# A change to a kernel

A Trainium2 kernel in raw Bass. Each change is traced through the code before it is run; then its result is given, and at the end why.

## The inputs

From the reference program:

~~~python
kernel_name = 'mk_conv_seq_d2_conv_nchw64_r2_2a6a9c'
~~~

The reference program's inputs, by name, type and shape:

~~~text
x: float32 [8, 32, 128, 128]
L0_conv_conv_w: float32 [72, 32]
L0_conv_bn_gamma: float32 [72]
L0_conv_bn_beta: float32 [72]
L0_conv_bn_mean: float32 [72]
L0_conv_bn_var: float32 [72]
L0_conv_lamb_l: float32 [32]
L0_conv_lamb_h: float32 [32]
L0_conv_inside_all: float32 [32, 1, 1]
L1_conv_w1: float32 [32, 32, 20, 20]
~~~

## The kernel

This version passes the check below. Parts that the changes do not touch are left out, as marked.

~~~python
from contextlib import ExitStack
import numpy as np
import concourse.bass as bass
from concourse import mybir
N, C, H = 8, 32, 128
MODES = 20
GROUPS, TAPS = 8, 9
J, Q, S = 4, 3, 2
PHI = 6
B10 = 10
SLOTS = 16
KINDS = 32
FRQ = S * PHI
PLANE = FRQ * B10
NINT, NCOL, NROW = 2 * PLANE, 2 * FRQ * 8, S * 2 * 4 * B10
NCOEF = NINT + NCOL + NROW
NT = TAPS + 2
NTG = GROUPS * TAPS
NLOG = NTG + 2
TERMS = 6
BLURRED = 5
NCOLS = N + N - BLURRED
GRP = PHI * B10
HALF = 33
NW = 2 * HALF
NF = MODES + 1
TRIPLES = 12
BPAD = 32
REACH = 4
O_TW = 0
O_LH = O_TW + 2 * NW
O_TURN = O_LH + 3 * H
NINV = O_TURN + S * Q * C
O_BT = 4 * PLANE
O_ONE = 0
# ... lines 36 to 38 left out
O_SEL = O_M3 + C
NTAP = O_SEL + 128
P_L, P_H, P_IN = 0, C, 2 * C
P_GAMMA = 3 * C
P_BETA, P_MEAN, P_VAR = P_GAMMA + 1, P_GAMMA + 2, P_GAMMA + 3
NPAR = P_GAMMA + 4
def frequency(s, j, q):
    a = min(Q * j + q, MODES // 2)
    return a if s == 0 else (MODES - a) % MODES
def column(s, b):
    return b if s == 0 else (MODES - b) % MODES
def channel(p):
    m, hs, g, k = p // 16, p // 8 % 2, p // 4 % 2, p % 4
    return 16 * m + 8 * hs + 2 * k + g
# ... lines 53 to 55 left out
def blur_matrix(n):
    k = gaussian()
    m = np.zeros((n, n))
    for o in range(n):
        for i in range(2 * REACH + 1):
            m[o, min(max(o + i - REACH, 0), n - 1)] += k[i]
    return m
def forward_tables():
    th = 2 * np.pi / H
# ... lines 65 to 70 left out
        for at in (0, 14):
# ... lines 72 to 94 left out
    rows = np.zeros((4, NT, S, 2, 2, 2, B10))
    basis = np.zeros((4, 4, S, PHI, B10))
    for cl in range(4):
# ... lines 98 to 131 left out
    coef = np.concatenate([a_part, b_part[[1, 0, 3, 2]]], 2)
    basis = np.repeat(basis.reshape(4, 4 * PLANE), C, axis=0)
    basis = np.concatenate([basis, np.tile(blur_matrix(N).T.reshape(1, -1), (128, 1))], 1)
    return lt.reshape(H, 128), t2, coef, basis
def inverse_table():
    th = 2 * np.pi / H
    h = np.arange(H)
    kept = np.concatenate([np.arange(HALF), np.arange(H - HALF, H)])
    tw = np.zeros((2, 2, BPAD, H))
    for row in range(MODES + 1):
        b = row % MODES
        tw[0, 0, row], tw[0, 1, row] = np.cos(th * h * b), -np.sin(th * h * (b + 1))
        tw[1, 0, row], tw[1, 1, row] = -np.sin(th * h * b), -np.cos(th * h * (b + 1))
    rows = blur_matrix(H)
    tw = (tw.reshape(128, H) @ rows.T)[:, kept] * (0.5 / (H * H))
    tw[:, HALF] = 0
# ... lines 148 to 176 left out
def hartley_conv_kernel(nc, x, lt_in, t2_in, coef_in, basis_in, inv_in, tap_in, params, conv_wt, mix_w, out):
    fp32 = mybir.dt.float32
    ALU = mybir.AluOpType
    ACT = mybir.ActivationFunctionType
    AX = mybir.AxisListType
    HC = C // 2
    def view(ap, *dims):
        return bass.AP(tensor=ap.tensor, offset=ap.offset, ap=[ap.ap[0], *[list(d) for d in dims]])
    ctx = ExitStack()
    with ctx:
        def sb(name, shape):
            return ctx.enter_context(nc.sbuf_tensor(name, shape, fp32))
        def sem(name):
            return ctx.enter_context(nc.semaphore(name))
        RING = 3
        x_ring = sb("x_ring", [H, RING, HC, 2, H])
        k_lt = sb("k_lt", [H, 128])
        k_t2 = sb("k_t2", [H, 4, S, 64])
# ... lines 195 to 197 left out
        k_tap = sb("k_tap", [NLOG, NTAP])
        par = sb("par", [NLOG, NPAR])
# ... lines 200 to 207 left out
        taps_by_c = sb("taps_by_c", [NLOG, C])
        kb = sb("kb", [128, C])
        row_coef = sb("row_coef", [128, NROW])
# ... lines 211 to 218 left out
        eo = sb("eo", [128, GRP, 3, N])
        eo_raw = sb("eo_raw", [128, N - BLURRED, GRP, 3])
        idle = sb("idle", [128, 256])
        mixin = sb("mixin", [128, GRP, 3, 4, NCOLS])
        mixed = sb("mixed", [Q * C, 2, S, 2, NCOLS, BPAD])
        modes = sb("modes", [128, 2, (HC + 2) * NF + 1])
        cols = sb("cols", [128, 2, TRIPLES, NW])
        rows = sb("rows", [128, 2, C // 2, 2, H])
        ps = ctx.enter_context(nc.psum_tensor("ps", [128, 8, 512], fp32))
        lt_here, t2_here, taps_here, coef_here, inv_here = map(
            sem, ("lt_here", "t2_here", "taps_here", "coef_here", "inv_here"))
# ... lines 230 to 232 left out
        s1_done, y_done, s2_done, d_done = map(sem, ("s1_done", "y_done", "s2_done", "d_done"))
        logit_done, tanh_done, taps_done, sel_done, kb_done, coef_done = map(
            sem, ("logit_done", "tanh_done", "taps_done", "sel_done", "kb_done", "coef_done"))
        row_coef_done, row_step, row_done, col_step, terms_done, xht_done = map(
            sem, ("row_coef_done", "row_step", "row_done", "col_step", "terms_done", "xht_done"))
        spread_done, acc_done, eo_done = map(
            sem, ("spread_done", "acc_done", "eo_done"))
        raw_done = [sem(f"raw_done{i}") for i in range(N - BLURRED)]
        placed_pool = sem("placed_pool")
        zeroed, placed_act, placed_dve, mix_done, mixed_act, mixed_dve, shares_done = map(
            sem, ("zeroed", "placed_act", "placed_dve", "mix_done", "mixed_act", "mixed_dve", "shares_done"))
        gaps_zero, turned, modes_act, modes_dve, t_done, cols_act, cols_dve = map(
            sem, ("gaps_zero", "turned", "modes_act", "modes_dve", "t_done", "cols_act", "cols_dve"))
        f_done, rows_act, rows_dve = map(sem, ("f_done", "rows_act", "rows_dve"))
        out_done = [sem(f"out_done{i}") for i in range(2)]
        B_S2, B_COEF = 4, 6
        LOGIT, SELECT, QFN = 16, 400, 256
        B_TURN, B_T, B_F, B_MIX = 1, 3, (5, 6, 7), 4
        def inv(offset, *dims):
            return view(k_inv[:, offset:offset + 1], *dims)
        block = ctx.enter_context(nc.Block())
        CHUNKS = [(s, r, 6 if s == 0 else 5) for s in range(3) for r in range(2)]
        PLACED = (1, 1, 2, 2, 3, 3)
        ROUND = 3
        SHARES = {n: sum(1 for m in range(BLURRED, N) if blur_matrix(N)[n, m]) for n in range(N)}
        def shares_until(n):
            return sum(SHARES[i] for i in range(n + 1))
        @block.sync
        def _(sp):
            by_pair = x.rearrange("n (k g) h w -> n k (g h w)", g=2).rearrange("n k (q e) -> n q k e", e=2 * H)
            def load(n, hs):
                u = n % RING
                if n >= RING:
                    sp.wait_ge(s1_done, (n - RING) * 2 + hs + 1)
                for m in range(2):
                    k = slice(8 * m + 4 * hs, 8 * m + 4 * hs + 4)
                    sp.dma_start(x_ring[:, u, k, :, :].rearrange("q k r w -> q k (r w)"),
                                 by_pair[n, :, k, :]).then_inc(x_here[u][hs], 16)
            sp.dma_start(k_lt[:, :], lt_in).then_inc(lt_here, 16)
            load(0, 0)
            load(0, 1)
            sp.dma_start(k_t2[:, :, :, :].rearrange("p a s k -> p (a s k)"), t2_in).then_inc(t2_here, 16)
            load(1, 0)
            sp.dma_start(par[:, :], params).then_inc(taps_here, 16)
            sp.dma_start(conv_sb[:, :], conv_wt).then_inc(taps_here, 16)
            sp.dma_start(k_tap[:, :], tap_in).then_inc(taps_here, 16)
            load(1, 1)
            load(2, 0)
            for quad in range(4):
                sp.dma_start(k_coef[32 * quad:32 * quad + NT, :], coef_in[quad]).then_inc(coef_here, 16)
            sp.dma_start(k_basis[:, :], basis_in).then_inc(coef_here, 16)
            load(2, 1)
            for n in range(3, N):
# ... lines 286 to 304 left out
        def _(pe):
            mm = nc.tensor.matmul
            def keep_busy(count, bank=0):
                for _ in range(count):
                    mm(ps[:, bank, 0:256], idle[:, 0:128], idle[:, :], start=True, stop=True)
            def stage1(n, hs, r):
                u = n % RING
                if r == 0:
                    pe.wait_ge(x_here[u][hs], 32 * (n // RING) + 32)
                    if n >= 1:
                        pe.wait_ge(y_done, 2 * n - 1 + hs)
                for m in range(2):
                    for g in range(2):
                        k = 8 * m + 4 * hs
                        last = mm(ps[64 * m:64 * m + 64, 2 * hs + g, :], k_lt[64 * g:64 * g + 64, 64 * r:64 * r + 64],
                                  x_ring[64 * g:64 * g + 64, u, k:k + 4, r, :], start=(r == 0), stop=(r == 1))
                if r == 1:
                    last.then_inc(s1_done, 1)
# ... lines 323 to 345 left out
                   start=True, stop=True).then_inc(logit_done, 1)
            def select(n):
                pe.wait_ge(taps_done, n + 1)
                if n >= 1:
                    pe.wait_ge(terms_done, n)
                    pe.wait_ge(row_coef_done, n)
                mm(ps[:, B_COEF + 1, SELECT:SELECT + C], k_tap[:, O_SEL:], taps_by_c[:, :],
                   start=True, stop=True).then_inc(sel_done, 1)
            def coefficients(n):
                if n == 0:
                    pe.wait_ge(coef_here, 80)
                pe.wait_ge(kb_done, n + 1)
                if n >= 1:
                    pe.wait_ge(terms_done, n)
                    pe.wait_ge(row_coef_done, n)
                for cl in range(4):
                    mm(ps[32 * cl:32 * cl + 32, B_COEF, 0:NINT], kb[32 * cl:32 * cl + NT, :],
                       k_coef[32 * cl:32 * cl + NT, 0:NINT], start=True, stop=True)
                for cl in range(4):
                    r = 32 * (cl ^ 1)
                    last = mm(ps[32 * cl:32 * cl + 32, B_COEF + 1, 0:NCOL + NROW], kb[r:r + NT, :],
                              k_coef[r:r + NT, NINT:], start=True, stop=True)
                last.then_inc(coef_done, 1)
            pe.wait_ge(idle_ready, 1)
            keep_busy(4)
            pe.wait_ge(lt_here, 16)
            for n in range(N):
                if n in (1, 2):
                    keep_busy(3 - n, B_COEF + 1)
                stage1(n, 0, 0)
                if n >= 2:
                    select(n - 2)
# ... lines 378 to 394 left out
            pe.wait_ge(inv_here, 16)
            pe.wait_ge(terms_done, N)
            keep_busy(4)
            for half in weights_here:
                pe.wait_ge(half, 16)
            pe.wait_ge(zeroed, 2)
            pe.wait_ge(placed_act, 1)
            pe.wait_ge(placed_dve, 1)
            pe.wait_ge(placed_pool, 1)
            for hi in range(2):
                for bh in range(2):
                    for b in range(5 * bh, 5 * bh + 5):
                        for q in range(Q):
                            at = (b % 5) * 8 * NCOLS
                            grp = (hi * Q + q) * B10 + b
                            for s in range(S):
                                last = mm(ps[q * C:(q + 1) * C, B_MIX + 2 * hi + bh, at:at + 8 * NCOLS],
                                          w_sb[:, s * GRP + grp, :], mixin[:, grp, 1 - s:3 - s, :, :],
                                          start=(s == 0), stop=(s == 1))
                    last.then_inc(mix_done, 1)
            def turn(n):
                if n >= 2:
                    pe.wait_ge(modes_act, n - 1)
                    pe.wait_ge(modes_dve, n - 1)
                if SHARES[n]:
                    pe.wait_ge(shares_done, shares_until(n))
                for j in (0, 2, 1, 3):
                    if n == 0 and j < 2:
                        pe.wait_ge(mixed_act, j + 1)
                        pe.wait_ge(mixed_dve, j + 1)
                    for s in range(S):
                        here = [q for q in range(Q) if (Q * j + q <= MODES // 2 if s == 0
                                                        else 0 < Q * j + q < MODES // 2)]
                        a = Q * j + here[0] if s == 0 else MODES - (Q * j + here[-1])
                        first = here[0] if s == 0 else Q - 1 - here[-1]
                        size = len(here) * HC
                        for quad in range(4):
                            slot = a + quad % 2
                            at = O_TURN + (s * Q + first) * C + quad // 2 * HC
                            last = mm(ps[32 * quad:32 * quad + 32, B_TURN + n % 2, slot * HC:slot * HC + size],
                                      mixed[:, j % 2, s, j // 2, n, :],
                                      view(k_inv[0:Q * C, at:at + 1], (C, len(here)), (1, HC)),
                                      start=True, stop=True)
                last.then_inc(turned, 1)
            def await_modes(n):
                pe.wait_ge(modes_act, n + 1)
                pe.wait_ge(modes_dve, n + 1)
                if n >= 1:
                    pe.wait_ge(cols_act, n)
                    pe.wait_ge(cols_dve, n)
            def to_columns(n, u):
                for t in range(TRIPLES // 2):
# ... lines 447 to 456 left out
            def to_rows(n, u, part, next_columns=False):
                if part == 0:
                    pe.wait_ge(cols_act, n + 1)
                    pe.wait_ge(cols_dve, n + 1)
                for k in range(3 * part, 3 * part + 3):
                    s, r, nt = CHUNKS[k]
                    if k >= 3:
                        pe.wait_ge(rows_dve if k % 2 == 0 else rows_act, n * ROUND + PLACED[k - 3])
                    elif n >= 1:
                        pe.wait_ge(rows_dve if k % 2 == 0 else rows_act, (n - 1) * ROUND + PLACED[k + 3])
                    if k == 2 and next_columns:
                        await_modes(n + 1)
                    for g in range(2):
                        last = mm(ps[64 * g:64 * g + 64, B_F[k % 3], 0:nt * NW],
                                  inv(O_LH + s * H + r * H // 2, (1, H // 2)),
                                  cols[:, u, 6 * g:6 * g + nt, :], start=True, stop=True)
                    last.then_inc(f_done, 1)
            pe.wait_ge(gaps_zero, 1)
            turn(0)
            turn(1)
            await_modes(0)
# ... lines 478 to 482 left out
                if n + 2 < N:
                    turn(n + 2)
                to_rows(n, n % 2, 1)
        def place_modes(copy, half, n):
            part = slice(64 * half, 64 * half + 64)
            return copy(view(modes[part, n % 2, 0:1], (NF, HC), (1, NF)),
                        view(ps[part, B_TURN + n % 2, 0:1], (1, HC), (HC, NF)))
        def place_rows(copy, k, u):
            s, r, nt = CHUNKS[k]
            return copy(view(rows[:, u, s, r, 0:1], (3 * 2 * H, nt), (H - HALF, 2), (1, HALF)),
                        view(ps[:, B_F[k % 3], 0:1], (NW, nt), (HALF, 2), (1, HALF)))
        def unmix(copy, hi, bh):
            for par in range(2):
                at = 5 * bh if par == 0 else MODES - 5 * bh
                step = 1 if par == 0 else -1
                last = copy(view(mixed[:, hi, par, 0, 0, at:at + 1], (BPAD, 2 * NCOLS), (step * B10, 2), (step, 5)),
                            view(ps[0:Q * C, B_MIX + 2 * hi + bh, 4 * NCOLS * par:4 * NCOLS * par + 1],
                                 (1, 2 * NCOLS), (2 * NCOLS, 2), (8 * NCOLS, 5)))
            return last
        def beside(cl):
            return cl % 2 * 2 + cl // 2
        def place_blurred(copy, cl):
            part = slice(C * cl, C * cl + C)
            return copy(view(mixin[part, 0, 0, beside(cl), 0:1], (4 * NCOLS, 3 * GRP), (1, N)),
                        view(eo[part, 0, 0, 0:1], (N, 3 * GRP), (1, N)))
        def place_plane(copy, cl, plane):
            part = slice(C * cl, C * cl + C)
            return copy(view(mixin[part, 0, plane, beside(cl), 0:1], (12 * NCOLS, GRP), (1, N)),
                        view(eo[part, 0, plane, 0:1], (3 * N, GRP), (1, N)))
        def make_raw(tt, n):
            i, u = n - BLURRED, n % 2
            plus, minus = xht[:, u, 0:GRP], xht[:, u, GRP:]
            tt(eo_raw[:, i, :, 0], plus, minus, ALU.subtract).then_inc(raw_done[i], 1)
            tt(eo_raw[:, i, :, 1], plus, minus, ALU.add).then_inc(raw_done[i], 1)
            tt(eo_raw[:, i, :, 2], minus, plus, ALU.subtract).then_inc(raw_done[i], 1)
        def place_raw(copy, i, cl):
            part = slice(C * cl, C * cl + C)
            return copy(view(mixin[part, 0, 0, beside(cl), N + i:N + i + 1], (4 * NCOLS, 3 * GRP)),
                        view(eo_raw[part, i, 0, 0:1], (1, 3 * GRP)))
        @block.scalar
        def _(act):
            def spread_taps(n):
                act.wait_ge(logit_done, n + 1)
                act.wait_ge(tanh_done, n + 1)
                nc.scalar.activation(tanh_sb[0:NTG, :], ps[0:NTG, B_S2, LOGIT:LOGIT + 1], ACT.Tanh,
                                     bias=bn[0:NTG, 1:2], scale=bn[0:NTG, 0:1]).then_inc(tanh_done, 1)
                act.wait_ge(tanh_done, n + 2)
                nc.scalar.mul(taps_by_c[:, :], spreads[:, :], tanh_sb[:, 0:1]).then_inc(taps_done, 1)
            def keep_kb(n):
                act.wait_ge(sel_done, n + 1)
                nc.scalar.copy(kb[:, :], ps[:, B_COEF + 1, SELECT:SELECT + C]).then_inc(kb_done, 1)
            def keep_row_coef(n):
                act.wait_ge(coef_done, n + 1)
                if n >= 1:
                    act.wait_ge(row_step, 3 * n - 2)
                nc.scalar.copy(row_coef[:, :], ps[:, B_COEF + 1, NCOL:NCOL + NROW]).then_inc(row_coef_done, 1)
            act.wait_ge(setup, 1)
            nc.scalar.activation(bn[:, 3:4], bn[:, 2:3], ACT.Sqrt).then_inc(root_done, 1)
            nc.scalar.activation(bn[:, 7:8], bn[:, 2:3], ACT.Tanh)
            act.wait_ge(taps_here, 48)
            nc.scalar.copy(tanh_sb[:, :], k_tap[:, O_ONE:O_ONE + 1]).then_inc(tanh_done, 1)
            act.wait_ge(spreads_done, 2)
            for n in range(1, N + 1):
                if n >= 2:
                    keep_kb(n - 2)
                    if n == N:
                        act.wait_ge(zeroed, 2)
                        act.wait_ge(eo_done, 1)
                        for cl in range(3):
                            place_plane(nc.scalar.copy, cl, 0)
                    keep_row_coef(n - 2)
                spread_taps(n - 1)
            act.wait_ge(eo_done, 2)
            place_plane(nc.scalar.copy, 0, 1)
            keep_kb(N - 1)
            place_plane(nc.scalar.copy, 1, 1)
            keep_row_coef(N - 1)
            place_plane(nc.scalar.copy, 2, 1)
            act.wait_ge(eo_done, 3)
            for cl in range(3):
                place_plane(nc.scalar.copy, cl, 2)
            for i in range(N - BLURRED):
                act.wait_ge(raw_done[i], 3)
                for cl in range(2):
                    last = place_raw(nc.scalar.copy, i, cl)
            last.then_inc(placed_act, 1)
            for i in range(2):
                act.wait_ge(mix_done, 2 * i + 1)
                unmix(nc.scalar.copy, i, 0).then_inc(mixed_act, 1)
            def modes_step(n, u):
                act.wait_ge(turned, n + 1)
                if n >= 2:
                    act.wait_ge(t_done, n * 2 - 2)
                place_modes(nc.scalar.copy, 0, n).then_inc(modes_act, 1)
            def cols_step(n, u):
                act.wait_ge(t_done, n * 2 + 1)
                nc.scalar.copy(cols[:, u, 0:6, :], ps[:, B_T, 0:6 * NW]).then_inc(cols_act, 1)
            def rows_step(n, chunks):
                if n >= 2 and chunks[0] < 3:
                    act.wait_ge(out_done[n % 2], n // 2 * 48)
                for k in chunks:
                    act.wait_ge(f_done, n * 6 + k + 1)
                    place_rows(nc.scalar.copy, k, n % 2).then_inc(rows_act, 1)
            modes_step(0, 0)
            cols_step(0, 0)
# ... lines 588 to 596 left out
        def _(dve):
# ... lines 598 to 623 left out
            def turn_rows(n, hs):
                dve.wait_ge(s1_done, 2 * n + hs + 1)
                if n >= 2:
                    dve.wait_ge(s2_done, n - 1)
                nc.vector.transpose(view(y_sb[:, n % 2, 0, 8 * hs, 0:1], (KINDS, 8), (KINDS * HC, 4), (1, 32)),
                                    view(ps[:, 2 * hs, 0:1], (1, 1024))).then_inc(y_done, 1)
            def turn_columns(n):
                dve.wait_ge(s2_done, n + 1)
                if n >= 2:
                    dve.wait_ge(row_step, 3 * (n - 2) + 1)
                nc.vector.transpose(data[:, n % 2, :, :].rearrange("p a k -> p (a k)"),
                                    view(ps[:, B_S2, 0:1], (1, SLOTS), (32, C))).then_inc(d_done, 1)
            def products(n):
                u = n % 2
                dve.wait_ge(coef_done, n + 1)
                coef = lambda bank, at, *dims: view(ps[:, B_COEF + bank, at:at + 1], *dims)
                here = lambda slot, kind, *dims: view(data[:, u, slot, kind:kind + 1], *dims)
                tt(view(terms[:, u, 0, 0:1], (1, 2), (TERMS * B10, FRQ), (TERMS, B10)),
                   here(2, 0, (B10, 2), (KINDS, FRQ), (1, B10)), coef(0, 0, (PLANE, 2), (B10, FRQ), (1, B10)), ALU.mult)
                dve.wait_ge(row_coef_done, n + 1)
                tt(view(col_prod[:, 0, 0:1], (8 * FRQ, 2), (8, FRQ), (1, 4)), here(2, 20, (0, 2), (KINDS, FRQ), (1, 4)),
                   coef(1, 0, (8 * FRQ, 2), (8, FRQ), (1, 4)), ALU.mult)
                tt(view(col_prod[:, 0, 4:5], (8, 2 * FRQ), (2, 2), (1, 2)), here(0, 20, (0, 2 * FRQ), (KINDS, 2), (2, 2)),
                   coef(1, 4, (8, 2 * FRQ), (2, 2), (1, 2)), ALU.mult).then_inc(col_step, 1)
                dve.wait_ge(col_step, 2 * n + 1)
                tr(coef(0, QFN, (1, 2 * FRQ)), col_prod[:, :, :], AX.X, ALU.add).then_inc(col_step, 1)
                dve.wait_ge(col_step, 2 * n + 2)
                tt(view(terms[:, u, 0, 2:3], (1, 2), (TERMS * B10, FRQ), (TERMS, B10)),
                   view(k_basis[:, 0:1], (PLANE, 2), (B10, FRQ), (1, B10)),
                   coef(0, QFN, (FRQ, 2), (1, FRQ), (0, B10)), ALU.mult).then_inc(terms_done, 1)
            def total(n):
                dve.wait_ge(terms_done, n + 1)
                dve.wait_ge(row_done, n + 1)
                if n == 2:
                    dve.wait_ge(acc_done, 1)
                elif 2 < n < BLURRED + 2:
                    dve.wait_ge(spread_done, n - 2)
                elif n >= BLURRED + 2:
                    dve.wait_ge(raw_done[n - BLURRED - 2], 3)
                tr(xht[:, n % 2, :], terms[:, n % 2, :, :], AX.X, ALU.add).then_inc(xht_done, 1)
            def raw_planes(n):
                dve.wait_ge(xht_done, n + 1)
                make_raw(tt, n)
            turn_rows(0, 0)
            turn_rows(0, 1)
            setup_taps()
# ... lines 670 to 675 left out
                    total(n - 2)
                turn_rows(n, 1)
            total(N - 3)
            turn_columns(N - 1)
            products(N - 2)
            raw_planes(N - 3)
            dve.wait_ge(eo_done, 3)
            dve.wait_ge(zeroed, 2)
            place_blurred(nc.vector.tensor_copy, 3)
            total(N - 2)
            products(N - 1)
            total(N - 1)
            raw_planes(N - 1)
            dve.wait_ge(raw_done[2], 3)
            for cl in (2, 3):
                last = place_raw(nc.vector.tensor_copy, 2, cl)
            last.then_inc(placed_dve, 1)
            for quad in range(4):
                slot = NF - 1 if quad % 2 == 0 else 0
                last = nc.vector.memset(view(ps[32 * quad:32 * quad + 32, B_TURN, slot * HC:slot * HC + 1],
                                             (512, 2), (1, HC)), 0.0)
            last.then_inc(gaps_zero, 1)
            for i in range(2):
                dve.wait_ge(mix_done, 2 * i + 2)
                unmix(nc.vector.tensor_copy, i, 1).then_inc(mixed_dve, 1)
            weight = blur_matrix(N)
            def shares(n):
                done = shares_until(n - 1)
                for m in range(BLURRED, N):
                    if weight[n, m]:
                        if done == 0:
                            dve.wait_ge(mixed_act, 2)
                            dve.wait_ge(mixed_dve, 2)
                        if done > shares_until(n - 1):
                            dve.wait_ge(shares_done, done)
                        there = view(mixed[:, 0, 0, 0, n, 0:1], (NCOLS * BPAD, 8), (1, BPAD))
                        more = view(mixed[:, 0, 0, 0, N + m - BLURRED, 0:1], (NCOLS * BPAD, 8), (1, BPAD))
                        stt(there, more, float(weight[n, m]), there,
                            op0=ALU.mult, op1=ALU.add).then_inc(shares_done, 1)
                        done += 1
            def modes_step(n, u):
                dve.wait_ge(turned, n + 1)
                if n >= 2:
                    dve.wait_ge(t_done, n * 2 - 2)
                place_modes(nc.vector.tensor_copy, 1, n).then_inc(modes_dve, 1)
            def cols_step(n, u):
                dve.wait_ge(t_done, n * 2 + 2)
                nc.vector.tensor_copy(cols[:, u, 6:TRIPLES, :],
                                      ps[:, B_T + 1, 0:(TRIPLES - 6) * NW]).then_inc(cols_dve, 1)
            def rows_step(n, chunks):
                if n >= 2 and chunks[0] < 3:
                    dve.wait_ge(out_done[n % 2], n // 2 * 48)
                for k in chunks:
                    dve.wait_ge(f_done, n * 6 + k + 1)
                    place_rows(nc.vector.tensor_copy, k, n % 2).then_inc(rows_dve, 1)
            shares(1)
            modes_step(0, 0)
            cols_step(0, 0)
            modes_step(1, 1)
            shares(2)
            for n in range(N):
                rows_step(n, (1,))
                if n + 1 < N:
# ... lines 739 to 745 left out
        def _(pool):
            tt = nc.gpsimd.tensor_tensor
            nc.gpsimd.memset(mixin[:, :, :, :, :], 0.0)
            nc.gpsimd.memset(mixed[:, :, :, :, :, :], 0.0)
            nc.gpsimd.memset(modes[:, :, :], 0.0).then_inc(zeroed, 1)
            def border_rows(n):
                u = n % 2
                pool.wait_ge(row_coef_done, n + 1)
                if n >= 2:
                    pool.wait_ge(xht_done, n - 1)
                for s in range(S):
                    at = 0 if s == 0 else 14
                    last = tt(view(row_prod[:, s, 0, 0, 0:1], (4 * B10, 2), (2 * B10, 2), (1, 2 * B10)),
                              view(data[:, u, at, 0:1], (0, 2), (KINDS, 2), (1, 2 * B10)),
                              view(row_coef[:, s * 8 * B10:s * 8 * B10 + 1], (4 * B10, 2), (2 * B10, 2), (1, 2 * B10)), ALU.mult)
                last.then_inc(row_step, 1)
                pool.wait_ge(row_step, 3 * n + 1)
                tt(view(row_half[:, 0, 0, 0, 0:1], (2 * B10, 4), (1, 2 * B10)),
                   view(row_prod[:, 0, 0, 0, 0:1], (4 * B10, 4), (1, 2 * B10)),
                   view(row_prod[:, 0, 0, 1, 0:1], (4 * B10, 4), (1, 2 * B10)), ALU.add).then_inc(row_step, 1)
                pool.wait_ge(row_step, 3 * n + 2)
                tt(view(row_fn[:, 0, 0, 0:1], (B10, 4), (1, B10)), view(row_half[:, 0, 0, 0, 0:1], (2 * B10, 4), (1, B10)),
                   view(row_half[:, 0, 0, 1, 0:1], (2 * B10, 4), (1, B10)), ALU.add).then_inc(row_step, 1)
                pool.wait_ge(row_step, 3 * n + 3)
                for s in range(S):
                    last = tt(view(terms[:, u, s * GRP, 4:5], (1, 2), (TERMS * B10, PHI), (TERMS, B10)),
                              view(k_basis[:, 2 * PLANE + s * GRP:2 * PLANE + s * GRP + 1], (PLANE, 2), (B10, PHI), (1, B10)),
                              view(row_fn[:, s, 0, 0:1], (B10, 2), (0, PHI), (1, B10)), ALU.mult)
                last.then_inc(row_done, 1)
            def blur(n):
                lo, hi = max(n - REACH, 0), min(n + REACH, N - 1) + 1
                pool.wait_ge(xht_done, n + 1)
                src = view(xht[:, n % 2, 0:1], (0, hi - lo), (1, PLANE))
                weight = view(k_basis[:, O_BT + n * N + lo:O_BT + n * N + lo + 1], (1, hi - lo), (0, PLANE))
                if n == 0:
                    pool.wait_ge(coef_here, 80)
                    tt(acc[:, lo:hi, :], src, weight, ALU.mult).then_inc(acc_done, 1)
                    return
                pool.wait_ge(acc_done, n)
                tt(spread[:, lo:hi, :], src, weight, ALU.mult).then_inc(spread_done, 1)
                pool.wait_ge(spread_done, n)
                tt(acc[:, lo:hi, :], acc[:, lo:hi, :], spread[:, lo:hi, :], ALU.add).then_inc(acc_done, 1)
            def planes():
                pool.wait_ge(acc_done, BLURRED)
                plus = view(acc[:, 0, 0:1], (PLANE, N), (1, GRP))
                minus = view(acc[:, 0, GRP:GRP + 1], (PLANE, N), (1, GRP))
                for plane, (a, b, op) in enumerate(((plus, minus, ALU.subtract), (plus, minus, ALU.add),
                                                    (minus, plus, ALU.subtract))):
                    tt(view(eo[:, 0, plane, 0:1], (1, N), (3 * N, GRP)), a, b, op).then_inc(eo_done, 1)
            nc.gpsimd.memset(acc[:, REACH + 1:, :], 0.0)
            nc.gpsimd.memset(rows[:, :, :, :, :], 0.0).then_inc(zeroed, 1)
            for n in range(N):
                border_rows(n)
                if n == BLURRED:
                    planes()
                if n < BLURRED:
                    blur(n)
            pool.wait_ge(xht_done, N - 1)
            make_raw(tt, N - 2)
            for i in range(2):
                pool.wait_ge(raw_done[i], 3)
            for i in range(2):
                for cl in (2, 3):
                    last = place_raw(nc.gpsimd.tensor_copy, i, cl)
            last.then_inc(placed_pool, 1)
def kernel(**inputs):
    import concourse.bacc as bacc
    from concourse.bass_utils import run_bass_kernel_spmd
    lt, t2, coef, basis = forward_tables()
# ... lines 815 to 826 left out
    def per_channel(a):
        return np.broadcast_to(np.asarray(a).reshape(1, C)[:, order], (NLOG, C))
# ... lines 829 to 848 left out
    args = [nc.dram_tensor(k, a.shape, mybir.dt.from_np(a.dtype), kind="ExternalInput").ap()
            for k, a in arrays.items()]
    out = nc.dram_tensor("out", (N, C, H, H), mybir.dt.float32, kind="ExternalOutput").ap()
# ... lines 852 to 855 left out
~~~

## The check

Each version is built for the chip and then run in the instruction-level simulator with its race detector on. The run must end, and the outputs must be finite and agree with the reference within bounds. A version can fail by a data race, a semaphore race, a deadlock, NaN or inf, wrong values, a read of memory that it has not written, or a refusal by the build. The simulator fills memory that was never written with NaN and refuses most reads of bytes that still belong to an earlier tile.

## Change 1, to the kernel above

~~~diff
--- before.py
+++ after.py
@@ -18,7 +18,7 @@
 NTG = GROUPS * TAPS
 NLOG = NTG + 2
 TERMS = 6
-BLURRED = 5
+BLURRED = 4
 NCOLS = N + N - BLURRED
 GRP = PHI * B10
 HALF = 33
@@ -220,10 +220,10 @@
         eo_raw = sb("eo_raw", [128, N - BLURRED, GRP, 3])
         idle = sb("idle", [128, 256])
         mixin = sb("mixin", [128, GRP, 3, 4, NCOLS])
-        mixed = sb("mixed", [Q * C, 2, S, 2, NCOLS, BPAD])
+        mixed = sb("mixed", [Q * C, 2, S, 2, NCOLS, 2, BPAD])
         modes = sb("modes", [128, 2, (HC + 2) * NF + 1])
         cols = sb("cols", [128, 2, TRIPLES, NW])
-        rows = sb("rows", [128, 2, C // 2, 2, H])
+        rows = x_ring
         ps = ctx.enter_context(nc.psum_tensor("ps", [128, 8, 512], fp32))
         lt_here, t2_here, taps_here, coef_here, inv_here = map(
             sem, ("lt_here", "t2_here", "taps_here", "coef_here", "inv_here"))
@@ -241,11 +241,13 @@
         placed_pool = sem("placed_pool")
         zeroed, placed_act, placed_dve, mix_done, mixed_act, mixed_dve, shares_done = map(
             sem, ("zeroed", "placed_act", "placed_dve", "mix_done", "mixed_act", "mixed_dve", "shares_done"))
-        gaps_zero, turned, modes_act, modes_dve, t_done, cols_act, cols_dve = map(
-            sem, ("gaps_zero", "turned", "modes_act", "modes_dve", "t_done", "cols_act", "cols_dve"))
+        turned, modes_act, modes_dve, t_done, cols_act, cols_dve = map(
+            sem, ("turned", "modes_act", "modes_dve", "t_done", "cols_act", "cols_dve"))
         f_done, rows_act, rows_dve = map(sem, ("f_done", "rows_act", "rows_dve"))
         out_done = [sem(f"out_done{i}") for i in range(2)]
-        B_S2, B_COEF = 4, 6
+        B_S2 = 4
+        B_COEF = (6,) * (N - 1) + (2,)
+        B_SELECT = (7,) * (N - 1) + (1,)
         LOGIT, SELECT, QFN = 16, 400, 256
         B_TURN, B_T, B_F, B_MIX = 1, 3, (5, 6, 7), 4
         def inv(offset, *dims):
@@ -254,7 +256,7 @@
         CHUNKS = [(s, r, 6 if s == 0 else 5) for s in range(3) for r in range(2)]
         PLACED = (1, 1, 2, 2, 3, 3)
         ROUND = 3
-        SHARES = {n: sum(1 for m in range(BLURRED, N) if blur_matrix(N)[n, m]) for n in range(N)}
+        SHARES = {n: sum(1 if n else 2 for m in range(BLURRED, N) if blur_matrix(N)[n, m]) for n in range(N)}
         def shares_until(n):
             return sum(SHARES[i] for i in range(n + 1))
         @block.sync
@@ -271,11 +273,11 @@
             sp.dma_start(k_lt[:, :], lt_in).then_inc(lt_here, 16)
             load(0, 0)
             load(0, 1)
-            sp.dma_start(k_t2[:, :, :, :].rearrange("p a s k -> p (a s k)"), t2_in).then_inc(t2_here, 16)
-            load(1, 0)
             sp.dma_start(par[:, :], params).then_inc(taps_here, 16)
             sp.dma_start(conv_sb[:, :], conv_wt).then_inc(taps_here, 16)
             sp.dma_start(k_tap[:, :], tap_in).then_inc(taps_here, 16)
+            sp.dma_start(k_t2[:, :, :, :].rearrange("p a s k -> p (a s k)"), t2_in).then_inc(t2_here, 16)
+            load(1, 0)
             load(1, 1)
             load(2, 0)
             for quad in range(4):
@@ -346,32 +348,29 @@
                    start=True, stop=True).then_inc(logit_done, 1)
             def select(n):
                 pe.wait_ge(taps_done, n + 1)
-                if n >= 1:
+                if 1 <= n < N - 1:
                     pe.wait_ge(terms_done, n)
                     pe.wait_ge(row_coef_done, n)
-                mm(ps[:, B_COEF + 1, SELECT:SELECT + C], k_tap[:, O_SEL:], taps_by_c[:, :],
+                mm(ps[:, B_SELECT[n], SELECT:SELECT + C], k_tap[:, O_SEL:], taps_by_c[:, :],
                    start=True, stop=True).then_inc(sel_done, 1)
             def coefficients(n):
                 if n == 0:
                     pe.wait_ge(coef_here, 80)
                 pe.wait_ge(kb_done, n + 1)
-                if n >= 1:
-                    pe.wait_ge(terms_done, n)
-                    pe.wait_ge(row_coef_done, n)
                 for cl in range(4):
-                    mm(ps[32 * cl:32 * cl + 32, B_COEF, 0:NINT], kb[32 * cl:32 * cl + NT, :],
+                    mm(ps[32 * cl:32 * cl + 32, B_COEF[n], 0:NINT], kb[32 * cl:32 * cl + NT, :],
                        k_coef[32 * cl:32 * cl + NT, 0:NINT], start=True, stop=True)
                 for cl in range(4):
                     r = 32 * (cl ^ 1)
-                    last = mm(ps[32 * cl:32 * cl + 32, B_COEF + 1, 0:NCOL + NROW], kb[r:r + NT, :],
+                    last = mm(ps[32 * cl:32 * cl + 32, B_COEF[n] + 1, 0:NCOL + NROW], kb[r:r + NT, :],
                               k_coef[r:r + NT, NINT:], start=True, stop=True)
                 last.then_inc(coef_done, 1)
             pe.wait_ge(idle_ready, 1)
             keep_busy(4)
             pe.wait_ge(lt_here, 16)
             for n in range(N):
-                if n in (1, 2):
-                    keep_busy(3 - n, B_COEF + 1)
+                if n == 1:
+                    keep_busy(2, B_COEF[0])
                 stage1(n, 0, 0)
                 if n >= 2:
                     select(n - 2)
@@ -397,10 +396,10 @@
             keep_busy(4)
             for half in weights_here:
                 pe.wait_ge(half, 16)
-            pe.wait_ge(zeroed, 2)
+            pe.wait_ge(zeroed, 1)
             pe.wait_ge(placed_act, 1)
             pe.wait_ge(placed_dve, 1)
-            pe.wait_ge(placed_pool, 1)
+            pe.wait_ge(placed_pool, 3)
             for hi in range(2):
                 for bh in range(2):
                     for b in range(5 * bh, 5 * bh + 5):
@@ -414,31 +413,32 @@
                     last.then_inc(mix_done, 1)
             def turn(n):
                 if n >= 2:
-                    pe.wait_ge(modes_act, n - 1)
-                    pe.wait_ge(modes_dve, n - 1)
-                if SHARES[n]:
+                    pe.wait_ge(modes_act, 2 * n - 2)
+                    pe.wait_ge(modes_dve, 2 * n - 2)
+                if n and SHARES[n]:
                     pe.wait_ge(shares_done, shares_until(n))
                 for j in (0, 2, 1, 3):
                     if n == 0 and j < 2:
                         pe.wait_ge(mixed_act, j + 1)
                         pe.wait_ge(mixed_dve, j + 1)
+                        if SHARES[0]:
+                            pe.wait_ge(shares_done, j + 1)
                     for s in range(S):
                         here = [q for q in range(Q) if (Q * j + q <= MODES // 2 if s == 0
                                                         else 0 < Q * j + q < MODES // 2)]
                         a = Q * j + here[0] if s == 0 else MODES - (Q * j + here[-1])
                         first = here[0] if s == 0 else Q - 1 - here[-1]
                         size = len(here) * HC
-                        for quad in range(4):
-                            slot = a + quad % 2
-                            at = O_TURN + (s * Q + first) * C + quad // 2 * HC
-                            last = mm(ps[32 * quad:32 * quad + 32, B_TURN + n % 2, slot * HC:slot * HC + size],
-                                      mixed[:, j % 2, s, j // 2, n, :],
+                        for half in range(2):
+                            at = O_TURN + (s * Q + first) * C + half * HC
+                            last = mm(ps[64 * half:64 * half + 64, B_TURN + n % 2, a * HC:a * HC + size],
+                                      view(mixed[:, j % 2, s, j // 2, n, 0, 0:1], (1, 2 * BPAD)),
                                       view(k_inv[0:Q * C, at:at + 1], (C, len(here)), (1, HC)),
                                       start=True, stop=True)
                 last.then_inc(turned, 1)
             def await_modes(n):
-                pe.wait_ge(modes_act, n + 1)
-                pe.wait_ge(modes_dve, n + 1)
+                pe.wait_ge(modes_act, 2 * n + 2)
+                pe.wait_ge(modes_dve, 2 * n + 2)
                 if n >= 1:
                     pe.wait_ge(cols_act, n)
                     pe.wait_ge(cols_dve, n)
@@ -471,7 +471,6 @@
                                   inv(O_LH + s * H + r * H // 2, (1, H // 2)),
                                   cols[:, u, 6 * g:6 * g + nt, :], start=True, stop=True)
                     last.then_inc(f_done, 1)
-            pe.wait_ge(gaps_zero, 1)
             turn(0)
             turn(1)
             await_modes(0)
@@ -483,10 +482,10 @@
                 if n + 2 < N:
                     turn(n + 2)
                 to_rows(n, n % 2, 1)
-        def place_modes(copy, half, n):
-            part = slice(64 * half, 64 * half + 64)
-            return copy(view(modes[part, n % 2, 0:1], (NF, HC), (1, NF)),
-                        view(ps[part, B_TURN + n % 2, 0:1], (1, HC), (HC, NF)))
+        def place_modes(copy, quad, n):
+            part, shift = slice(32 * quad, 32 * quad + 32), quad % 2
+            return copy(view(modes[part, n % 2, shift:shift + 1], (NF, HC), (1, MODES)),
+                        view(ps[part, B_TURN + n % 2, 0:1], (1, HC), (HC, MODES)))
         def place_rows(copy, k, u):
             s, r, nt = CHUNKS[k]
             return copy(view(rows[:, u, s, r, 0:1], (3 * 2 * H, nt), (H - HALF, 2), (1, HALF)),
@@ -495,9 +494,9 @@
             for par in range(2):
                 at = 5 * bh if par == 0 else MODES - 5 * bh
                 step = 1 if par == 0 else -1
-                last = copy(view(mixed[:, hi, par, 0, 0, at:at + 1], (BPAD, 2 * NCOLS), (step * B10, 2), (step, 5)),
+                last = copy(view(mixed[:, hi, par, 0, 0, 0, at:at + 1], (2 * BPAD, 2 * NCOLS), (BPAD, 2), (step * B10, 2), (step, 5)),
                             view(ps[0:Q * C, B_MIX + 2 * hi + bh, 4 * NCOLS * par:4 * NCOLS * par + 1],
-                                 (1, 2 * NCOLS), (2 * NCOLS, 2), (8 * NCOLS, 5)))
+                                 (1, 2 * NCOLS), (0, 2), (2 * NCOLS, 2), (8 * NCOLS, 5)))
             return last
         def beside(cl):
             return cl % 2 * 2 + cl // 2
@@ -505,10 +504,6 @@
             part = slice(C * cl, C * cl + C)
             return copy(view(mixin[part, 0, 0, beside(cl), 0:1], (4 * NCOLS, 3 * GRP), (1, N)),
                         view(eo[part, 0, 0, 0:1], (N, 3 * GRP), (1, N)))
-        def place_plane(copy, cl, plane):
-            part = slice(C * cl, C * cl + C)
-            return copy(view(mixin[part, 0, plane, beside(cl), 0:1], (12 * NCOLS, GRP), (1, N)),
-                        view(eo[part, 0, plane, 0:1], (3 * N, GRP), (1, N)))
         def make_raw(tt, n):
             i, u = n - BLURRED, n % 2
             plus, minus = xht[:, u, 0:GRP], xht[:, u, GRP:]
@@ -530,12 +525,12 @@
                 nc.scalar.mul(taps_by_c[:, :], spreads[:, :], tanh_sb[:, 0:1]).then_inc(taps_done, 1)
             def keep_kb(n):
                 act.wait_ge(sel_done, n + 1)
-                nc.scalar.copy(kb[:, :], ps[:, B_COEF + 1, SELECT:SELECT + C]).then_inc(kb_done, 1)
+                nc.scalar.copy(kb[:, :], ps[:, B_SELECT[n], SELECT:SELECT + C]).then_inc(kb_done, 1)
             def keep_row_coef(n):
                 act.wait_ge(coef_done, n + 1)
                 if n >= 1:
                     act.wait_ge(row_step, 3 * n - 2)
-                nc.scalar.copy(row_coef[:, :], ps[:, B_COEF + 1, NCOL:NCOL + NROW]).then_inc(row_coef_done, 1)
+                nc.scalar.copy(row_coef[:, :], ps[:, B_COEF[n] + 1, NCOL:NCOL + NROW]).then_inc(row_coef_done, 1)
             act.wait_ge(setup, 1)
             nc.scalar.activation(bn[:, 3:4], bn[:, 2:3], ACT.Sqrt).then_inc(root_done, 1)
             nc.scalar.activation(bn[:, 7:8], bn[:, 2:3], ACT.Tanh)
@@ -546,24 +541,22 @@
                 if n >= 2:
                     keep_kb(n - 2)
                     if n == N:
-                        act.wait_ge(zeroed, 2)
-                        act.wait_ge(eo_done, 1)
-                        for cl in range(3):
-                            place_plane(nc.scalar.copy, cl, 0)
+                        place_blurred(nc.scalar.copy, 1)
+                        place_blurred(nc.scalar.copy, 2)
                     keep_row_coef(n - 2)
+                if n == N - 1:
+                    act.wait_ge(eo_done, 3)
+                    act.wait_ge(zeroed, 1)
+                    place_blurred(nc.scalar.copy, 0)
                 spread_taps(n - 1)
-            act.wait_ge(eo_done, 2)
-            place_plane(nc.scalar.copy, 0, 1)
             keep_kb(N - 1)
-            place_plane(nc.scalar.copy, 1, 1)
+            act.wait_ge(raw_done[0], 3)
+            place_raw(nc.scalar.copy, 0, 0)
             keep_row_coef(N - 1)
-            place_plane(nc.scalar.copy, 2, 1)
-            act.wait_ge(eo_done, 3)
-            for cl in range(3):
-                place_plane(nc.scalar.copy, cl, 2)
-            for i in range(N - BLURRED):
+            place_raw(nc.scalar.copy, 0, 1)
+            for i, classes in ((1, (0, 1)), (2, (0, 1)), (3, (0,))):
                 act.wait_ge(raw_done[i], 3)
-                for cl in range(2):
+                for cl in classes:
                     last = place_raw(nc.scalar.copy, i, cl)
             last.then_inc(placed_act, 1)
             for i in range(2):
@@ -573,11 +566,14 @@
                 act.wait_ge(turned, n + 1)
                 if n >= 2:
                     act.wait_ge(t_done, n * 2 - 2)
-                place_modes(nc.scalar.copy, 0, n).then_inc(modes_act, 1)
+                for quad in range(2):
+                    place_modes(nc.scalar.copy, quad, n).then_inc(modes_act, 1)
             def cols_step(n, u):
                 act.wait_ge(t_done, n * 2 + 1)
                 nc.scalar.copy(cols[:, u, 0:6, :], ps[:, B_T, 0:6 * NW]).then_inc(cols_act, 1)
             def rows_step(n, chunks):
+                if n == 0 and chunks[0] < 3:
+                    act.wait_ge(zeroed, 2)
                 if n >= 2 and chunks[0] < 3:
                     act.wait_ge(out_done[n % 2], n // 2 * 48)
                 for k in chunks:
@@ -636,7 +632,7 @@
             def products(n):
                 u = n % 2
                 dve.wait_ge(coef_done, n + 1)
-                coef = lambda bank, at, *dims: view(ps[:, B_COEF + bank, at:at + 1], *dims)
+                coef = lambda bank, at, *dims: view(ps[:, B_COEF[n] + bank, at:at + 1], *dims)
                 here = lambda slot, kind, *dims: view(data[:, u, slot, kind:kind + 1], *dims)
                 tt(view(terms[:, u, 0, 0:1], (1, 2), (TERMS * B10, FRQ), (TERMS, B10)),
                    here(2, 0, (B10, 2), (KINDS, FRQ), (1, B10)), coef(0, 0, (PLANE, 2), (B10, FRQ), (1, B10)), ALU.mult)
@@ -661,9 +657,6 @@
                 elif n >= BLURRED + 2:
                     dve.wait_ge(raw_done[n - BLURRED - 2], 3)
                 tr(xht[:, n % 2, :], terms[:, n % 2, :, :], AX.X, ALU.add).then_inc(xht_done, 1)
-            def raw_planes(n):
-                dve.wait_ge(xht_done, n + 1)
-                make_raw(tt, n)
             turn_rows(0, 0)
             turn_rows(0, 1)
             setup_taps()
@@ -676,40 +669,34 @@
                     total(n - 2)
                 turn_rows(n, 1)
             total(N - 3)
+            dve.wait_ge(eo_done, 3)
+            dve.wait_ge(zeroed, 1)
+            place_blurred(nc.vector.tensor_copy, 3)
             turn_columns(N - 1)
             products(N - 2)
-            raw_planes(N - 3)
-            dve.wait_ge(eo_done, 3)
-            dve.wait_ge(zeroed, 2)
-            place_blurred(nc.vector.tensor_copy, 3)
+            products(N - 1)
             total(N - 2)
-            products(N - 1)
             total(N - 1)
-            raw_planes(N - 1)
-            dve.wait_ge(raw_done[2], 3)
-            for cl in (2, 3):
-                last = place_raw(nc.vector.tensor_copy, 2, cl)
+            dve.wait_ge(xht_done, N)
+            make_raw(tt, N - 1)
+            dve.wait_ge(raw_done[3], 3)
+            for cl in (1, 2, 3):
+                last = place_raw(nc.vector.tensor_copy, 3, cl)
             last.then_inc(placed_dve, 1)
-            for quad in range(4):
-                slot = NF - 1 if quad % 2 == 0 else 0
-                last = nc.vector.memset(view(ps[32 * quad:32 * quad + 32, B_TURN, slot * HC:slot * HC + 1],
-                                             (512, 2), (1, HC)), 0.0)
-            last.then_inc(gaps_zero, 1)
-            for i in range(2):
-                dve.wait_ge(mix_done, 2 * i + 2)
-                unmix(nc.vector.tensor_copy, i, 1).then_inc(mixed_dve, 1)
             weight = blur_matrix(N)
-            def shares(n):
-                done = shares_until(n - 1)
+            def shares(n, his=None):
+                first = his or 0
+                done = shares_until(n - 1) + first
                 for m in range(BLURRED, N):
                     if weight[n, m]:
-                        if done == 0:
-                            dve.wait_ge(mixed_act, 2)
-                            dve.wait_ge(mixed_dve, 2)
-                        if done > shares_until(n - 1):
+                        if done == first:
+                            dve.wait_ge(mixed_act, 1 + (his != 0))
+                            dve.wait_ge(mixed_dve, 1 + (his != 0))
+                        if done > shares_until(n - 1) + first:
                             dve.wait_ge(shares_done, done)
-                        there = view(mixed[:, 0, 0, 0, n, 0:1], (NCOLS * BPAD, 8), (1, BPAD))
-                        more = view(mixed[:, 0, 0, 0, N + m - BLURRED, 0:1], (NCOLS * BPAD, 8), (1, BPAD))
+                        used = ((2 * BPAD * NCOLS, 8 if his is None else 4), (BPAD, 2), (1, NF))
+                        there = view(mixed[:, first, 0, 0, n, 0, 0:1], *used)
+                        more = view(mixed[:, first, 0, 0, N + m - BLURRED, 0, 0:1], *used)
                         stt(there, more, float(weight[n, m]), there,
                             op0=ALU.mult, op1=ALU.add).then_inc(shares_done, 1)
                         done += 1
@@ -717,22 +704,30 @@
                 dve.wait_ge(turned, n + 1)
                 if n >= 2:
                     dve.wait_ge(t_done, n * 2 - 2)
-                place_modes(nc.vector.tensor_copy, 1, n).then_inc(modes_dve, 1)
+                for quad in range(2, 4):
+                    place_modes(nc.vector.tensor_copy, quad, n).then_inc(modes_dve, 1)
             def cols_step(n, u):
                 dve.wait_ge(t_done, n * 2 + 2)
                 nc.vector.tensor_copy(cols[:, u, 6:TRIPLES, :],
                                       ps[:, B_T + 1, 0:(TRIPLES - 6) * NW]).then_inc(cols_dve, 1)
             def rows_step(n, chunks):
+                if n == 0 and chunks[0] < 3:
+                    dve.wait_ge(zeroed, 2)
                 if n >= 2 and chunks[0] < 3:
                     dve.wait_ge(out_done[n % 2], n // 2 * 48)
                 for k in chunks:
                     dve.wait_ge(f_done, n * 6 + k + 1)
                     place_rows(nc.vector.tensor_copy, k, n % 2).then_inc(rows_dve, 1)
+            for i in range(2):
+                dve.wait_ge(mix_done, 2 * i + 2)
+                unmix(nc.vector.tensor_copy, i, 1).then_inc(mixed_dve, 1)
+                if SHARES[0]:
+                    shares(0, i)
             shares(1)
             modes_step(0, 0)
             cols_step(0, 0)
+            shares(2)
             modes_step(1, 1)
-            shares(2)
             for n in range(N):
                 rows_step(n, (1,))
                 if n + 1 < N:
@@ -746,7 +741,7 @@
         def _(pool):
             tt = nc.gpsimd.tensor_tensor
             nc.gpsimd.memset(mixin[:, :, :, :, :], 0.0)
-            nc.gpsimd.memset(mixed[:, :, :, :, :, :], 0.0)
+            nc.gpsimd.memset(mixed[:, :, :, :, :, :, :], 0.0)
             nc.gpsimd.memset(modes[:, :, :], 0.0).then_inc(zeroed, 1)
             def border_rows(n):
                 u = n % 2
@@ -792,22 +787,26 @@
                 for plane, (a, b, op) in enumerate(((plus, minus, ALU.subtract), (plus, minus, ALU.add),
                                                     (minus, plus, ALU.subtract))):
                     tt(view(eo[:, 0, plane, 0:1], (1, N), (3 * N, GRP)), a, b, op).then_inc(eo_done, 1)
+            def raw(n, classes):
+                pool.wait_ge(xht_done, n + 1)
+                make_raw(tt, n)
+                pool.wait_ge(raw_done[n - BLURRED], 3)
+                for cl in classes:
+                    last = place_raw(nc.gpsimd.tensor_copy, n - BLURRED, cl)
+                last.then_inc(placed_pool, 1)
             nc.gpsimd.memset(acc[:, REACH + 1:, :], 0.0)
-            nc.gpsimd.memset(rows[:, :, :, :, :], 0.0).then_inc(zeroed, 1)
             for n in range(N):
                 border_rows(n)
+                if n < BLURRED:
+                    blur(n)
                 if n == BLURRED:
                     planes()
-                if n < BLURRED:
-                    blur(n)
-            pool.wait_ge(xht_done, N - 1)
-            make_raw(tt, N - 2)
-            for i in range(2):
-                pool.wait_ge(raw_done[i], 3)
-            for i in range(2):
-                for cl in (2, 3):
-                    last = place_raw(nc.gpsimd.tensor_copy, i, cl)
-            last.then_inc(placed_pool, 1)
+                if n in (BLURRED, BLURRED + 1):
+                    raw(n, (2, 3))
+            raw(N - 2, (2, 3))
+            pool.wait_ge(placed_dve, 1)
+            pool.wait_ge(s1_done, 2 * N)
+            nc.gpsimd.memset(view(rows[:, 0, 0, 0, HALF:HALF + 1], (H, 2 * C), (1, H - 2 * HALF)), 0.0).then_inc(zeroed, 1)
 def kernel(**inputs):
     import concourse.bacc as bacc
     from concourse.bass_utils import run_bass_kernel_spmd
~~~

### Trace

1. Hunks, in order.
   - `BLURRED` 5→4, so `NCOLS` 11→12 and `eo_raw` holds four images.
   - `mixed` gains a two-copy dimension; `rows = x_ring`.
   - `gaps_zero` goes. `B_COEF` and `B_SELECT` become tuples: banks 6/7 for n<7; banks 2/3 and select bank 1 for n=7.
   - `SHARES[0]` counts double; the tap loads move earlier.
   - `select` and `coefficients` lose waits; `keep_busy` uses bank 6.
   - PE waits become `zeroed` 1 and `placed_pool` 3. `turn` writes 64-partition halves; `modes_*` counts double.
   - `place_modes` works per quadrant; `unmix` writes two copies.
   - Act, DVE and Pool share the placing differently. `products(7)` precedes `total(6)`. `shares` can take one hi. The memset of the gaps in `rows` comes last on Pool.

2. Space. `rows` frees 2·16·2·128·4 = 32768 bytes per partition. `mixed` grows from 11264 to 24576, `mixin` from 31680 to 34560, `eo_raw` from 2160 to 2880. The sum falls. In PSUM the mix output is 5·96 = 480 columns, within 512.

3. Is the blur still whole with four images? `blur(0)` writes `acc[:, 0:5]`, and the memset zeroes from 5. `blur(3)` reaches 0..7, then `planes` waits `acc_done` 4. For reuse of `xht`: `total(3..5)` wait `spread_done` 1, 2, 3, which are blurs 1, 2, 3. `total(6)` waits `raw_done[0]` (image 4), and `total(7)` waits `raw_done[1]` (image 5). Each names the last reader of that half.

4. Does every class land in `mixin`? Blurred: Act does 1 and 2 at n=8 and 0 at n=7; DVE does 3. Raw 0, 1, 2: Act classes 0, 1 and Pool 2, 3. Raw 3: Act 0, DVE 1, 2, 3. All are written once. Act and DVE wait `zeroed` 1 and `eo_done` 3 first. That `zeroed` increment sits on the `modes` memset, after `mixin` and `mixed` on Pool; each Q7 core takes its instructions in order and an instruction completes when all eight are done, so it covers both. Pool's own pieces cover partitions 64 up and follow its waits on `row_step`. PE waits `placed_pool` 3, matching raw(4), raw(5), raw(6).

5. Deadlock in the new Pool order? raw(4) waits `xht_done` 5, so `total(4)`, whose `row_done` 5 comes from `border_rows(4)`, issued before it. raw(5) needs `total(5)`, whose `row_done` 6 precedes raw(5). Act's `keep_row_coef(6)` needs `row_step` 16 from `border_rows(5)`, which sits after raw(4); no dependence returns. `products(7)` before `total(6)` needs `row_coef_done` 8, so `row_step` 19 from `border_rows(6)`, which needs raw(5) and `row_coef_done` 7. Neither needs `total(6)`. Then `border_rows(7)` waits `xht_done` 6, and raw(6) waits 7. No cycle. `terms` half 1 was last read by `total(5)`, ahead of `turn_columns(7)` on DVE; that one raises `d_done` 8, which PE awaits before it raises the `coef_done` 8 that `products(7)` waits for, and Pool has `xht_done` 6 for its part.

6. Do removed waits open bank 6/7 or `kb`? For n=1..6 `select(n)` still waits `terms_done` n and `row_coef_done` n, and `coefficients(n)` waits `kb_done` n+1, which follows that select. For n=7 the banks differ. `kb` is rewritten by `keep_kb(7)` after Act passed `coef_done` 7 in `keep_row_coef(6)`, so `coefficients(6)` has finished reading.

7. Banks 1, 2, 3 for n=7 were stage1 outputs, read by `turn_rows`. The order can come from `y_done` 16 ahead of `select(7)`. `stage2` and the loop tail are left out, so the line that consumes `y_sb` on PE cannot be quoted; this stays unproved. Within the printed lines, NINT = 240 fits bank 2 below QFN 256..280, and bank 3 holds 352. `products(7)` reads bank 3 only after `row_coef_done` 8, so Act and DVE do not collide there. Before `turn` reuses 1 and 2, and the column stage bank 3, PE waits `terms_done` N.

8. `keep_busy(2, B_COEF[0])` at n=1 writes bank 6. The first printed user of bank 6 is `coefficients(0)`, later on PE. Left-out lines could use it; that cannot be read here.

9. `rows` over `x_ring`. Indices `[:, u, s, r]` have the same extents, and u is 0 or 1. Could a store hit a live input? Pool waits `s1_done` 16 before the memset, and Act and DVE wait `zeroed` 2 before their first chunk of image 0. All input reads are therefore past. The memset starts at 33, steps 128 over 64 rows, 62 long: columns 33..94. `place_rows` fills 0..32 and 95..127. Chunks 6+5+5 = 16 fill every row, so no stale input remains.

10. `unmix`: destination (64,24),(32,2),(±10,2),(±1,5), source (1,24),(0,2),(24,2),(96,5). Is it legal? The Trainium skill's SBUF page gives an operand a 4-D element pattern with partitions counted separately; four free dimensions fit. Parity 0 writes 0..19, parity 1 writes 20..1; the remaining slot is zero from the memset. Act and DVE read different banks (bh).

11. `turn`: M=64 from the two adjacent copies, outputs at partitions 0 and 64. Both copies sit at slot a. `place_modes` shifts odd quadrants to 1..20 and even ones to 0..19, and the `modes` memset supplies the absent slot. PSUM slot 20 is no longer read, so losing the `gaps_zero` memset is harmless. Each engine raises its semaphore twice an image: `await_modes(n)` wants 2n+2, `turn(2)` wants 2 (image 0 done). Act reads quadrants 0, 1 and DVE 2, 3 of one bank; the PSUM page says different quadrants may be accessed together.

12. `shares`. `weight[0,4]` alone touches image 0: `shares(0,0)` waits 1 and 1, raises to 1; `shares(0,1)` waits 2 and 2, raises to 2. `turn(0)` waits `shares_done` 1 at j=0 and 2 at j=1; j=2 and j=3 follow with the same hi. `shares(1)` begins at done=2, so skips the mixed waits, but DVE has already passed both at 2. It ends at 4, which `turn(1)` awaits. If the weight were zero, done=0 equals `first` and the waits return. The stt pattern (768,8),(32,2),(1,21) updates both copies over all 21 slots, in three dimensions.

13. Weighing. No printed line shows a fault. The riskiest new access is the overlay of `rows` on `x_ring`, closed by `pool.wait_ge(s1_done, 2 * N)` with the `zeroed` 2 waits. What remains open is bank 1, 2, 3 reuse behind left-out `stage2`, and bank 6 in the filler; a data race would be the likeliest failure. The forecast is a pass.

Verdict before the run: it passes the check (chance of passing: 80 in 100).

### Result

The version was refused by the build.

~~~text
AssertionError: scalar_tensor_tensor: in0 lowers to [[6144, 96], [768, 4], [32, 2], [1, 21]], which has 3 free dimensions of more than one element; the compiler back end takes at most two besides the partition dimension (contiguous dimensions merge: slice or rearrange the operand so that they do, or issue one scalar_tensor_tensor per outer index) (the compiler back end: "ScalarTensorTensor instruction requires 2D or 3D inputs")
  line 851, in kernel: hartley_conv_kernel(nc, *args, out)
  line 592, in hartley_conv_kernel: @block.vector
  line 725, in _: shares(0, i)
  line 700, in shares: stt(there, more, float(weight[n, m]), there,
~~~

## Trying a fix

The build refuses `in0` of the `stt` in `shares(0, i)`, which is `more`. Its row step is 2·2·2·12·2·32 = 6144 over 96 partitions; the `used` pattern then gives [768, 4], [32, 2], [1, 21]. Change 1 split each image's slots into two copies and wrote `(BPAD, 2), (1, NF)`. A run of 21 does not reach the step of 32, so nothing merges and three free dimensions remain, where `scalar_tensor_tensor` takes two. Step 12 counted these three and let them pass. `there` and the calls with `his=None` share the pattern, so they share the fault. A repair must keep both copies updated in two free dimensions. The copies are adjacent, so a run of 2·32 = 64 covers them with `shares_done` counts unchanged; one `stt` per copy would alter those counts.

~~~diff
--- before.py
+++ after.py
@@ -695,5 +695,5 @@
                         if done > shares_until(n - 1) + first:
                             dve.wait_ge(shares_done, done)
-                        used = ((2 * BPAD * NCOLS, 8 if his is None else 4), (BPAD, 2), (1, NF))
+                        used = ((2 * BPAD * NCOLS, 8 if his is None else 4), (1, 2 * BPAD))
                         there = view(mixed[:, first, 0, 0, n, 0, 0:1], *used)
                         more = view(mixed[:, first, 0, 0, N + m - BLURRED, 0, 0:1], *used)
~~~

The operands lower to [768, 4] or [768, 8] with [1, 64], two free dimensions. The extra slots 21 to 31 of each copy are zero from the `mixed` memset, so they stay zero, and no semaphore count or space total changes. The four-dimensional copies in `unmix` come before this `stt` in both blocks and were already accepted. What the refusal may still hide is a race on banks 1 to 3 behind left-out `stage2`, or on bank 6; a pass is forecast. Chance of passing: 80 in 100.

The patched version failed with a data race.

~~~text
RaceCondition: Serialization hazard (Pool instruction with Q7 core 0 reading SBUF partitions 64-79 then Pool instruction with Q7 core 4 reading SBUF partitions 64-79): the earlier instruction is Pool instruction #53 and engine Pool is only synchronized with Pool instructions through #52 when the current instruction issues; two Q7 cores both reading, or both writing, the same 16 SBUF partitions at the same time can corrupt data and hang the Pool engine (seen on trn2 hardware). Make the Pool engine wait for the earlier instruction's completion before it issues the current one.
Earlier instruction:
I-2073 :  PL TensorCopy wait:S[raw_done0]>=3 out=[dt.float32@mixin_set+552980:[[8640, 32], [48, 180]]] in=[dt.float32@eo_raw_set+46080:[[720, 32], [1, 180]]] 
Current instruction:
[cut]
~~~

### A second try, on top of the first

The first fault is gone: the build passes, and a race it hid now shows. The earlier Pool instruction waits `raw_done0` >= 3 and reads `eo_raw_set+46080`; at 720 elements a row that is partition 64, so it is `place_raw` for class 2 in `raw(4)`. Q7 cores count from the operand's start, so core 0 serves partitions 64-79 there, while core 4 serves them in an instruction over all 128. The current instruction is cut; by program order it is likely the first `tt` of `border_rows(5)`. Change 1 moved these placings into the loop with no wait behind them. `raw(5)` before `border_rows(6)`, and `raw(6)` before the last memset of `rows`, repeat the slip. A repair must make Pool await its own placings. The end of `raw` serves all three, on `placed_pool`, which reaches 1, 2, 3.

~~~diff
--- before.py
+++ after.py
@@ -795,4 +795,5 @@
                     last = place_raw(nc.gpsimd.tensor_copy, n - BLURRED, cl)
                 last.then_inc(placed_pool, 1)
+                pool.wait_ge(placed_pool, n - BLURRED + 1)
             nc.gpsimd.memset(acc[:, REACH + 1:, :], 0.0)
             for n in range(N):
~~~

Each `raw` now ends only when its class 3 copy is complete, and with it the class 2 copy that every core took earlier. The wait names only increments issued just before it, so no deadlock arises, and PE's wait for 3 is unchanged. Classes 2 and 3 touch disjoint partitions, so they need no wait between them. A race on banks 1 to 3 for image 7, or a later fault over `x_ring`, may still be hidden; a pass is more likely. Chance of passing: 80 in 100.

The patched version passed the check.

The pass confirms both cures for the check; the patched version was not run on a chip. The first cures the operand's form, the second the core hazard, at the price of overlap between `raw`'s placings and Pool's next work. The waits after `raw(5)` and `raw(6)` were not tested alone. One statement was too strong: "one `stt` per copy would alter those counts". With `then_inc` on the second only, the counts would stay.

## Why change 1 failed

The message gives the first rule: `scalar_tensor_tensor` takes at most two free dimensions of more than one element besides the partition dimension, after contiguous ones merge. Before the change, `(NCOLS * BPAD, 8), (1, BPAD)` met it.

The second rule comes from the race report: two Q7 cores must not both read, or both write, the same 16 partitions at once. The GPSIMD page of the Trainium skill adds that consecutive Pool instructions are no barrier between cores. Before the change, Pool's placings were its last instructions, behind waits on `raw_done`, so no full-width instruction followed them.

On a chip. The build refuses this version, so no program exists and nothing reaches a chip.

The trace in hindsight. Step 12 went wrong first. It wrote "updates both copies over all 21 slots, in three dimensions" and closed there, without asking how many `scalar_tensor_tensor` accepts. Step 10 had tested `unmix` against a general 4-D element pattern, which does not show that every instruction takes all four; the scalar-operands page names an instruction layout of three 3-D patterns. Step 10's conclusion on the copy stands: the patched version keeps its four free dimensions.

Steps 4 and 5 missed the second fault. Step 4 asked whether Pool's pieces "cover partitions 64 up" and follow the memset; step 5 asked about cycles and the reuse of `terms`. Step 5 placed `border_rows(5)` after raw(4), but neither step asked which core serves partitions 64 to 127 in the placing and which in the instruction after it.

Step 13's "No printed line shows a fault" was false: the `stt` pattern and the end of `raw` are both printed. It ranked a data race as the likeliest failure, but looked for it in banks 1, 2, 3 and 6, and left out an operand refusal. The sizes in step 2 and the semaphore values in step 12 hold.

To carry over. When a tensor gains an axis, count each operand's free dimensions after merging contiguous ones, and compare with the limit of that instruction: `scalar_tensor_tensor` takes two besides the partition dimension, while the copy in `unmix` passes with four. When a Pool instruction on part of the partitions gains a successor with another start partition, work out which Q7 core serves each 16 partitions in both. Make Pool wait for the first to complete where two different cores would both read, or both write, the same 16 partitions, or where one reads what the other wrote.
